# A change to a kernel

A Trainium2 kernel in raw Bass. Each change is traced through the code before it is run; then its result is given, and at the end why.

## The inputs

From the reference program:

~~~python
kernel_name = 'mk_vit_tower_d1_tok_img1024_r4_b50127'
~~~

The reference program's inputs, by name, type and shape:

~~~text
x: float32 [64, 3, 96, 96]
L0_tok_W: float32 [256, 768]
L0_tok_b: float32 [256]
L0_tok_class_token: float32 [1, 1, 256]
L0_tok_pos_embedding: float32 [1, 37, 256]
L0_attn_Wq: float32 [256, 256]
L0_attn_bq: float32 [256]
L0_attn_Wk: float32 [256, 256]
L0_attn_bk: float32 [256]
L0_attn_Wv: float32 [256, 256]
L0_attn_bv: float32 [256]
L0_attn_Wo: float32 [256, 256]
L0_attn_bo: float32 [256]
L0_attn_R: float32 [16, 16]
L0_ffn_rms_w: float32 [256]
L0_ffn_gate_w: float32 [8, 256]
L0_ffn_W1: float32 [8, 256, 1024]
L0_ffn_b1: float32 [8, 1024]
L0_ffn_W2: float32 [8, 1024, 256]
L0_ffn_b2: float32 [8, 256]
~~~

## The kernel

This version passes the check below. Parts that the changes do not touch are left out, as marked.

~~~python
from contextlib import ExitStack
import concourse.bass as bass
from concourse import mybir
F32 = mybir.dt.float32
F32R = mybir.dt.float32r
I32 = mybir.dt.int32
ALU = mybir.AluOpType
ACT = mybir.ActivationFunctionType
AX = mybir.AxisListType
P = 128
IMGS, N = 64, 37
T = IMGS * N
NT = -(-T // P)
D = 256
KD = D // P
PIX = 768
KP = PIX // P
HD = 16
GI = 8
NG = IMGS // GI
GC = GI * N
SL = 64
NE, FF = 8, 1024
KF = FF // P
NS = (T + NE * (P - 1)) // P
LN_EPS, RMS_EPS, Z_EPS = 1e-5, 1e-6, 1e-8
KB = 1024
def pipeline(eng, n, skew, body, first=None, by=2):
    lo = first or (skew + 1 + by) // by * by
    hi = n // by * by
    for i in range(lo):
        body(i, i % by)
    with eng.Fori(lo // by, hi // by) as j:
        for u in range(by):
            body(by * j + u, u)
    for i in range(hi, n + skew):
        body(i, i % by)
def inside(i, n):
    return not isinstance(i, int) or 0 <= i < n
def after(eng, sem, count):
    if not isinstance(count, int) or count > 0:
        eng.wait_ge(sem, count)
def settle(eng, sem, count, settled, value):
    if not isinstance(count, int):
        eng.wait_ge(settled, value)
    eng.wait_ge(sem, count)
def vit_kernel(nc, xin, w_all, Rm, tok_b, cls_tok, pos, small_d, bo, W1, b1, W2, b2, consts, ids, out):
    with ExitStack() as ctx:
        def at(name, shape, dt, offset):
            return nc.alloc_sbuf_tensor_at(name, shape, dt, offset=offset)
        def sem(name):
            return ctx.enter_context(nc.semaphore(name))
        arena_bytes = 212832
        base = -(-nc.sbuf_base // 32) * 32
        ctx.enter_context(nc.sbuf_tensor("arena", [P, arena_bytes // 4], F32))
        class Region:
            def __init__(self, start, end):
                self.at, self.end = start, end
            def put(self, name, shape, dt):
                size = 4
                for s in shape[1:]:
                    size *= s
                size = -(-size // 32) * 32
                t = at(name, shape, dt, base + self.at)
                self.at += size
                assert self.at <= self.end, (name, self.at, self.end)
                return t
        EB = 4 * (KD * FF + KF * D)
        wff = at("wff", [P, NE, KD * FF + KF * D], F32, base)
        WEMB = KP * D
        WQKV = 3 * KD * D
# ... lines 72 to 83 left out
        late1 = Region(6 * EB, top0)
        w_raw = late1.put("w_raw", [P, WEMB + WQKV + KD * D], F32)
        x_lo = [late1.put(f"x_lo{p}", [P, KP, P], F32R) for p in range(2)]
        x_raw += [late1.put(f"x_raw{p}", [P, KP + 1, P], F32) for p in range(2, 4)]
# ... lines 88 to 97 left out
        ident, mask = cst[:, 0:P], cst[:, P:2 * P]
        upper, ones = cst[:, 2 * P:3 * P], cst[:, 3 * P:4 * P]
        iota = cst[:, 4 * P:5 * P]
        valid = cst[:, 5 * P:5 * P + 1]
# ... lines 102 to 132 left out
        ph2 = Region(bias_start, work_start)
        wq_hi = ph2.put("wq_hi", [P, 3, KD, D], F32R)
        wq_lo = ph2.put("wq_lo", [P, 3, KD, D], F32R)
        blk = ph2.put("blk", [P, P], F32)
        r_hi = ph2.put("r_hi", [P, P], F32R)
        r_lo = ph2.put("r_lo", [P, P], F32R)
        q_hi = ph2.put("q_hi", [P, KD, GC], F32R)
        q_lo = ph2.put("q_lo", [P, KD, GC], F32R)
# ... lines 141 to 144 left out
        work = Region(work_start, arena_bytes)
        wo_hi = work.put("wo_hi", [P, KD, D], F32R)
        wo_lo = work.put("wo_lo", [P, KD, D], F32R)
        bo_split = work.put("bo_split", [P, D], F32R)
        ones_r = work.put("ones_r", [P, P], F32R)
        work2 = Region(work.at, arena_bytes)
        rbd_raw = ph2.put("rbd_raw", [P, P], F32)
        bo_raw = work2.put("bo_raw", [P, D], F32)
        bo_tmp = work2.put("bo_tmp", [P, D], F32R)
        kv_t = [work2.put(f"kv_t{r}", [P, 4 * P], F32) for r in range(2)]
        qp = [work2.put("qp0", [P, KD, GC], F32), mid.put("qp1", [P, KD, GC], F32)]
# ... lines 156 to 162 left out
        R = NE * NT
# ... lines 164 to 184 left out
        actT = [ffn_a.put(f"actT{p}", [P, KF, P], F32) for p in range(2)]
        h2c = [ffn_a.put(f"h2c{p}", [P, D], F32) for p in range(2)]
        y_sb = ffn_a.put("y_sb", [P, D], F32)
        row = [ffn_b.put(f"row{p}", [P, D + 2], F32) for p in range(2)]
        x_sb = [ffn_b.put(f"x_sb{p}", [P, D], F32) for p in range(2)]
        xT = [ffn_b.put(f"xT{p}", [P, KD, P], F32) for p in range(2)]
        o_sb = [ffn_b.put(f"o_sb{p}", [P, D], F32) for p in range(2)]
        bank = [ctx.enter_context(nc.psum_tensor(f"bank{i}", [P, 2, 512], F32)) for i in range(4)]
        def bk(i):
            return bank[i // 2][:, i % 2, :]
        rows_d = nc.dram_tensor("rows_scratch", [NT * P, D + 2], F32).ap()
        out_rows = out.rearrange("b n d -> (b n) d")
        s = {}
        for name in (
            "w_in0 w_in1 w_rest_in tab_in cst_in zeroed w_emb_hi w_emb_lo w_hi w_split tab_sum tab_hi tab_lo tab_done blk_done rbd_zero r_in "
            "x_in0 x_in1 x_in2 x_in3 x_hi_ready x_lo_ready emb_half emb_mm h_ready bn_done var_ready std_ready rstd_ready xhat_ready "
            "xhat_T xn_hi_ready xn_lo_ready tail_zero bo_hi bo_ready "
            "v_mm q_mm k_mm v_ready q_hi_ready q_lo_ready sq_ready k_hi_ready k_lo_ready sk_ready fq_mm fk_mm "
            "qp_ready kp_ready pair_T pair_ready kv_mm kv_ready z_ready s_mm o_mm s_copied out_ready "
            "oh_ready ol_ready wo_mm h2_bn h2_mv h2_std h2_rstd h2_kept mr_saved g_ready h2_saved gate_done gT_mm gT_ready logits_mm "
            "rt rt_act rt_pe st_hot_ready hot_ready hot_mm payload_ready payload_pool gather_table tables "
            "wff_in bias_in "
            "gi_ready si_ready row_in0 row_in1 x_ready row_copied x_T xT_ready s1_mm pre_act act_ready act_T actT_a actT_b s2_mm y_ready o_ready "
            "o_saved0 o_saved1"
        ).split():
            s[name] = sem(name)
        S = type("S", (), s)
        x_in = [S.x_in0, S.x_in1, S.x_in2, S.x_in3]
        row_in, o_saved = [S.row_in0, S.row_in1], [S.o_saved0, S.o_saved1]
        block = ctx.enter_context(nc.Block())
        QC = WEMB + WQKV
        CST = 16 * 5
        WO_BANK = (0, 1, 5, 6)
        HB = KP // 2
        @block.sync
        def _(sp):
            def load_x(i, p):
                after(sp, S.x_lo_ready, 2 * (i - 3))
                sp.dma_start(x_raw[p][:], xin[bass.ds(i, 1)].rearrange("a p k t -> (a p) k t")
                             if not isinstance(i, int) else xin[i]).then_inc(x_in[p], 16)
            wh = HB * D
            sp.dma_start(w_raw[:, 0:wh], w_all[:, 0:wh]).then_inc(S.w_in0, 16)
            load_x(0, 0)
            sp.dma_start(w_raw[:, wh:WEMB], w_all[:, wh:WEMB]).then_inc(S.w_in1, 16)
            for o in (0, 64):
                sp.dma_start(tab_raw[o:o + N, :], pos[0]).then_inc(S.tab_in, 16)
                sp.dma_start(tab_add[o:o + 1, :], cls_tok[0]).then_inc(S.tab_in, 16)
                sp.dma_start(tab_add[o + 1:o + N, :], tok_b[None, :].broadcast_to([N - 1, D])).then_inc(S.tab_in, 16)
            load_x(1, 1)
            sp.dma_start(cst[:], consts).then_inc(S.cst_in, 16)
            sp.dma_start(small[:], small_d).then_inc(S.cst_in, 16)
            sp.dma_start(id1[:], ids).then_inc(S.cst_in, 16)
            for o in (0, 64):
                sp.dma_start(bo_raw[o:o + 1, :], bo[None, :]).then_inc(S.cst_in, 16)
            sp.dma_start(w_raw[:, WEMB:], w_all[:, WEMB:]).then_inc(S.w_rest_in, 16)
            sp.wait_ge(S.rbd_zero, 1)
            for h in range(P // HD):
                sp.dma_start(rbd_raw[h * HD:(h + 1) * HD, h * HD:(h + 1) * HD], Rm).then_inc(S.r_in, 16)
            load_x(2, 2)
            load_x(3, 3)
            with sp.Fori(1, NT // 4) as j:
                for p in range(4):
                    load_x(4 * j + p, p)
            for i in range(NT // 4 * 4, NT):
                load_x(i, i % 4)
            def load_expert(e, done):
                sp.dma_start(wff[:, e, 0:KD * FF].rearrange("p (k f) -> p k f", k=KD),
                             W1[e].rearrange("(k p) f -> p k f", p=P)).then_inc(done, 16)
                sp.dma_start(wff[:, e, KD * FF:].rearrange("p (k d) -> p k d", k=KF),
                             W2[e].rearrange("(k p) d -> p k d", p=P)).then_inc(done, 16)
            sp.wait_ge(S.xn_lo_ready, NT)
            load_expert(0, S.wff_in)
            load_expert(1, S.wff_in)
            load_expert(5, S.wff_in)
            sp.wait_ge(S.out_ready, NG)
            for e in range(2, 5):
                load_expert(e, S.wff_in)
            pair = NE // 4
            for c in range(5):
                i, n = 4 * c, min(4, NT - 4 * c)
                sp.wait_ge(S.h2_kept, i + n)
                sp.dma_start(rows_d[i * P:(i + n) * P, 0:D].rearrange("(i p) d -> p i d", p=P),
                             h_tok[:, i:i + n, :]).then_inc(S.h2_saved, 16)
                if c < 4:
                    sp.dma_start(b1_bc[:, c * pair:(c + 1) * pair, :],
                                 b1[None, c * pair:(c + 1) * pair].broadcast_to([P, pair, FF])).then_inc(S.bias_in, 16)
            sp.wait_ge(S.g_ready, NT)
            sp.dma_start(rows_d[:, D:].rearrange("(i p) d -> p i d", p=P), mr[:]).then_inc(S.mr_saved, 16)
            sp.dma_start(b2_bc[:], b2[None].broadcast_to([P, NE, D])).then_inc(S.bias_in, 16)
            sp.wait_ge(S.logits_mm, NT)
# ... lines 275 to 277 left out
        def _(pool):
            nc.gpsimd.memset(rbd_raw[:], 0.0).then_inc(S.rbd_zero, 1)
            for p in range(2):
                nc.gpsimd.memset(kp[p][:, :, :, N:], 0.0).then_inc(S.zeroed, 1)
# ... lines 282 to 286 left out
            nc.gpsimd.memset(eps_z[:], Z_EPS).then_inc(S.zeroed, 1)
            def body(i, p):
                for h in range(2):
                    settle(pool, S.x_hi_ready, 2 * i + h + 1, S.cst_in, CST)
                    after(pool, S.emb_mm if h else S.emb_half, i - 1)
                    ks = slice(h * HB, h * HB + HB)
                    nc.gpsimd.tensor_tensor(x_lo[p % 2][:, ks, :], x_raw[p][:, ks, :], x_hi[p % 2][:, ks, :].bitcast(F32),
                                            ALU.subtract).then_inc(S.x_lo_ready, 1)
            pipeline(pool, NT, 0, body, by=4)
            pool.wait_ge(S.xn_lo_ready, NT)
            nc.gpsimd.memset(vt[0][:, :, :, N:], 0.0).then_inc(S.tail_zero, 1)
            nc.gpsimd.memset(outT[:, :, T:], 0.0).then_inc(S.tail_zero, 1)
            def low_out(i, p):
                settle(pool, S.oh_ready, i + 1, S.cst_in, CST)
                after(pool, S.wo_mm, i - 3)
                nc.gpsimd.tensor_tensor(ol[p][:], outT[:, :, bass.ds(i * P, P)], oh[p][:].bitcast(F32),
                                        ALU.subtract).then_inc(S.ol_ready, 1)
            pipeline(pool, NT, 0, low_out, by=4)
            pool.wait_ge(S.st_hot_ready, 1)
            for c, val in ((0, id1[:]), (2, t19_2[:])):
                nc.gpsimd.tensor_tensor(payload[:, :, c, :], st_hot[:], val[:, :, None].broadcast_to([P, NT, NS]),
                                        ALU.mult).then_inc(S.payload_pool, 1)
            pool.wait_ge(S.h2_saved, 16 * 5)
            pool.wait_ge(S.mr_saved, 16)
            def gather(t, p):
                pool.wait_ge(S.gather_table, 1)
                after(pool, S.x_ready, t - 1)
                after(pool, S.row_copied, t - 1)
                after(pool, row_in[p], 16 * (t // 2))
                nc.gpsimd.tensor_copy(gi[p][:], gidx[:, bass.ds(t, 1)]).then_inc(S.gi_ready, 1)
                pool.wait_ge(S.gi_ready, t + 1)
                nc.gpsimd.tensor_tensor(spare[:], spare[:], spare[:], ALU.add)
                nc.gpsimd.indirect_dma_start(
                    row[p][:], None, rows_d, bass.IndirectOffsetOnAxis(ap=gi[p][:, 0:1], axis=0)
                ).then_inc(row_in[p], 16)
            def scatter(t, p):
                if isinstance(t, int):
                    pool.wait_ge(S.tables, 1)
                settle(pool, S.o_ready, t + 1, S.tables, 1)
                after(pool, o_saved[p], 16 * (t // 2))
                nc.gpsimd.tensor_copy(si[p][:], sidx[:, bass.ds(t, 1)]).then_inc(S.si_ready, 1)
                pool.wait_ge(S.si_ready, t + 1)
                nc.gpsimd.tensor_tensor(spare[:], spare[:], spare[:], ALU.add)
                nc.gpsimd.indirect_dma_start(
                    out_rows, bass.IndirectOffsetOnAxis(ap=si[p][:, 0:1], axis=0), o_sb[p][:], None,
                    bounds_check=T - 1, oob_is_err=False).then_inc(o_saved[p], 16)
            def body4(t, p):
                if inside(t, NS):
                    gather(t, p)
                if inside(t - 3, NS):
                    scatter(t - 3, 1 - p)
            pipeline(pool, NS, 3, body4)
            pool.wait_ge(S.o_saved0, 16 * (NS // 2))
            pool.wait_ge(S.o_saved1, 16 * (NS // 2))
        @block.scalar
        def _(act):
            def w_half(h):
                act.wait_ge(S.w_in1 if h else S.w_in0, 16)
                nc.scalar.copy(wemb_hi[:, h * HB:(h + 1) * HB, :].rearrange("p k d -> p (k d)"),
                               w_raw[:, h * HB * D:(h + 1) * HB * D]).then_inc(S.w_emb_hi, 1)
            w_half(0)
            def body(i, p):
                if inside(i, NT):
                    act.wait_ge(x_in[p], 16 * (i // 4 + 1))
                    for h in range(2):
                        after(act, S.emb_mm if h else S.emb_half, i - 1)
                        ks = slice(HB, KP + 1) if h else slice(0, HB)
                        nc.scalar.copy(x_hi[p % 2][:, ks, :], x_raw[p][:, ks, :]).then_inc(S.x_hi_ready, 1)
                    if isinstance(i, int) and i == 0:
                        w_half(1)
                    if isinstance(i, int) and i == 1:
                        act.wait_ge(S.zeroed, 5)
                j = i - 2
                if inside(j, NT):
                    act.wait_ge(S.var_ready, j + 1)
                    nc.scalar.activation(std[:, p % 2:p % 2 + 1], mvt[p % 2][:, 1:2], ACT.Sqrt,
                                         bias=eps_ln[:, 0:1]).then_inc(S.std_ready, 1)
                j = i - 3
                if inside(j, NT):
                    act.wait_ge(S.xhat_T, j + 1)
                    nc.scalar.copy(xn_hi[:, :, bass.ds(j * P, P)],
                                   bk(3 - p % 2)[:, 0:D].rearrange("p (k t) -> p k t", k=KD)).then_inc(S.xn_hi_ready, 1)
                if isinstance(i, int) and i == 2:
                    act.wait_ge(S.w_rest_in, 16)
                    nc.scalar.copy(wq_hi[:].rearrange("p a k d -> p (a k d)"), w_raw[:, WEMB:QC]).then_inc(S.w_hi, 1)
                    nc.scalar.copy(wo_hi[:].rearrange("p k d -> p (k d)"), w_raw[:, QC:]).then_inc(S.w_hi, 1)
                    act.wait_ge(S.r_in, 16 * (P // HD))
                    nc.scalar.mul(r_hi[:], rbd_raw[:], 0.25).then_inc(S.w_hi, 1)
            pipeline(act, NT, 3, body, 4, 4)
            def proj(g, mm, pair, hi, hi_ready, sq, sq_ready, bias_row, free):
                act.wait_ge(mm, g + 1)
                after(act, free, g)
                for m in range(KD):
                    ins = nc.scalar.activation(hi[:, m, :], bank[pair][:, m, 0:GC], ACT.Identity,
                                               bias=b_c[:, bias_row, m:m + 1])
                ins.then_inc(hi_ready, 1)
                for m in range(KD):
                    ins = nc.scalar.activation(sq[:, m, :], bank[pair][:, m, 0:GC], ACT.Square,
                                               bias=b_c[:, bias_row, m:m + 1])
                ins.then_inc(sq_ready, 1)
            def pairs(g, js):
                for j in js:
                    act.wait_ge(S.pair_T, 4 * g + j + 1)
                    after(act, S.kv_mm, 4 * g + j - 1)
                    nc.scalar.copy(kv_t[j % 2][:], bk(6 + j % 2)).then_inc(S.pair_ready, 1)
            def attend(i, p):
                g, h = i, i - 1
                if inside(h, NG):
                    act.wait_ge(S.s_mm, h + 1)
                    after(act, S.out_ready, h)
                    nc.scalar.activation(s_sb[:], bank[3][:, :, 0:GC], ACT.Identity, bias=eps_z[:, 0:1],
                                         scale=-2.0 * HD).then_inc(S.s_copied, 1)
                    pairs(h, (0, 1))
                if inside(g, NG):
                    proj(g, S.q_mm, 0, q_hi, S.q_hi_ready, s_q, S.sq_ready, 0, S.fq_mm)
                    proj(g, S.k_mm, 1, k_hi, S.k_hi_ready, s_k, S.sk_ready, 1, S.fk_mm)
                if inside(h, NG):
                    pairs(h, (2, 3))
                if inside(g, NG):
# ... lines 406 to 410 left out
                    nc.scalar.activation(kp[p][:, :, :, 0:N], bank[1][:, :, 0:GC].rearrange("p m (b t) -> p m b t", b=GI),
                                         ACT.Exp).then_inc(S.kp_ready, 1)
            pipeline(act, NG, 1, attend, 2)
            def residual(i, p):
                q = p % 2
                if inside(i, NT):
                    after(act, S.wo_mm, i - 3)
                    nc.scalar.copy(oh[p][:], outT[:, :, bass.ds(i * P, P)]).then_inc(S.oh_ready, 1)
                j = i - 2
                if inside(j, NT):
                    act.wait_ge(S.h2_bn, j + 1)
                    nc.scalar.copy(h_tok[:, bass.ds(j, 1), :].rearrange("p a d -> p (a d)"),
                                   bk(WO_BANK[(p + 2) % 4])[:, 0:D]).then_inc(S.h2_kept, 1)
                    act.wait_ge(S.h2_mv, j + 1)
# ... lines 425 to 427 left out
                if inside(j, NT):
                    act.wait_ge(S.gT_mm, j + 1)
                    nc.scalar.copy(gT[1 - q][:].rearrange("p k t -> p (k t)"), bk(3 - q)[:, 0:D]).then_inc(S.gT_ready, 1)
            act.wait_ge(S.out_ready, NG)
            act.wait_ge(S.tail_zero, 2)
            pipeline(act, NT, 3, residual, 4, 4)
            act.wait_ge(S.rt, 3)
            nc.scalar.activation(rt2[:], rt1[:], ACT.Exp).then_inc(S.rt_act, 1)
            def body4(i, p):
                q = 1 - p
                t = i - 3
                if inside(t, NS):
                    act.wait_ge(S.act_T, t + 1)
                    after(act, S.s2_mm, t - 1)
                    nc.scalar.copy(actT[q][:, 0:KF // 2, :].rearrange("p k t -> p (k t)"), bk(4)).then_inc(S.actT_a, 1)
                t = i - 2
                if inside(t, NS):
# ... lines 445 to 447 left out
                if inside(t, NS):
                    act.wait_ge(S.x_T, t + 1)
                    after(act, S.s1_mm, t - 1)
                    for k in range(KD):
                        ins = nc.scalar.mul(xT[q][:, k, :], bk(6)[:, k * P:(k + 1) * P], rms_c[:, k:k + 1])
                    ins.then_inc(S.xT_ready, 1)
            act.wait_ge(S.tables, 1)
            pipeline(act, NS, 3, body4)
        @block.vector
        def _(dve):
            V = nc.vector
            V.memset(tab[:].bitcast(F32), 0.0).then_inc(S.tab_done, 1)
            for h in range(2):
                dve.wait_ge(S.w_emb_hi, h + 1)
                V.tensor_tensor(wemb_lo[:, h * HB:(h + 1) * HB, :].rearrange("p k d -> p (k d)"),
                                w_raw[:, h * HB * D:(h + 1) * HB * D],
                                wemb_hi[:, h * HB:(h + 1) * HB, :].rearrange("p k d -> p (k d)").bitcast(F32),
                                ALU.subtract).then_inc(S.w_emb_lo, 1)
            dve.wait_ge(S.tab_in, 96)
            for o in (0, 64):
# ... lines 468 to 474 left out
            V.tensor_tensor(tab[64:64 + N, :], tab_raw[64:64 + N, :], tab_tmp[64:64 + N, :].bitcast(F32),
                            ALU.subtract).then_inc(S.tab_done, 1)
            dve.wait_ge(S.cst_in, CST)
            V.tensor_scalar(blk[:], mask, -0.5 / HD, None, ALU.mult).then_inc(S.blk_done, 1)
            V.tensor_tensor(gate_rms[:], gate_sb, rms_c[:, :, None].broadcast_to([P, KD, NE]), ALU.mult).then_inc(S.gate_done, 1)
            def body(i, p):
                j = i - 1
                if inside(j, NT):
                    dve.wait_ge(S.emb_mm, j + 1)
                    V.tensor_copy(h_tok[:, bass.ds(j, 1), :].rearrange("p a d -> p (a d)"),
                                  bk(1 - p)[:, 0:D]).then_inc(S.h_ready, 1)
                    V.bn_stats(bn[1 - p][:], bk(1 - p)[:, 0:D]).then_inc(S.bn_done, 1)
                    settle(dve, S.bn_done, j + 1, S.cst_in, CST)
                    V.bn_aggr(mvt[1 - p][:], bn[1 - p][:]).then_inc(S.var_ready, 1)
                j = i - 2
                if inside(j, NT):
                    dve.wait_ge(S.std_ready, j + 1)
                    V.reciprocal(rstd[:, p:p + 1], std[:, p:p + 1]).then_inc(S.rstd_ready, 1)
                    dve.wait_ge(S.rstd_ready, j + 1)
                    dve.wait_ge(S.h_ready, j + 1)
                    after(dve, S.xhat_T, j - 1)
                    V.tensor_scalar(xhat[p][:], h_tok[:, bass.ds(j, 1), :].rearrange("p a d -> p (a d)"),
                                    mvt[p][:, 0:1], rstd[:, p:p + 1],
                                    ALU.subtract, ALU.mult).then_inc(S.xhat_ready, 1)
                j = i - 3
                if inside(j, NT):
                    dve.wait_ge(S.xn_hi_ready, j + 1)
                    V.tensor_tensor(xn_lo[:, :, bass.ds(j * P, P)],
                                    bk(3 - p)[:, 0:D].rearrange("p (k t) -> p k t", k=KD),
                                    xn_hi[:, :, bass.ds(j * P, P)].bitcast(F32), ALU.subtract).then_inc(S.xn_lo_ready, 1)
                if isinstance(i, int) and i == 2:
                    dve.wait_ge(S.w_hi, 3)
                    V.tensor_tensor(wq_lo[:].rearrange("p a k d -> p (a k d)"), w_raw[:, WEMB:QC],
                                    wq_hi[:].rearrange("p a k d -> p (a k d)").bitcast(F32), ALU.subtract)
                    V.tensor_tensor(wo_lo[:].rearrange("p k d -> p (k d)"), w_raw[:, QC:],
                                    wo_hi[:].rearrange("p k d -> p (k d)").bitcast(F32), ALU.subtract)
                    V.scalar_tensor_tensor(r_lo[:], rbd_raw[:], 0.25, r_hi[:].bitcast(F32), ALU.mult,
                                           ALU.subtract).then_inc(S.w_split, 1)
                    V.tensor_copy(ones_r[:], ones)
                    V.memset(bo_split[:].bitcast(F32), 0.0).then_inc(S.bo_hi, 1)
                    dve.wait_ge(S.bo_hi, 1)
                    V.tensor_copy(bo_split[0:1, :], bo_raw[0:1, :])
                    V.tensor_copy(bo_tmp[64:65, :], bo_raw[64:65, :]).then_inc(S.bo_hi, 1)
                    dve.wait_ge(S.bo_hi, 2)
                    V.tensor_tensor(bo_split[64:65, :], bo_raw[64:65, :], bo_tmp[64:65, :].bitcast(F32),
                                    ALU.subtract).then_inc(S.bo_ready, 1)
            pipeline(dve, NT, 3, body)
            def low_part(g, pair, bias_row, hi, hi_ready, other, lo, lo_ready, free):
                dve.wait_ge(hi_ready, g + 1)
                dve.wait_ge(other, g + 1)
                after(dve, free, g)
                for m in range(KD):
                    ins = V.scalar_tensor_tensor(lo[:, m, :], bank[pair][:, m, 0:GC], b_c[:, bias_row, m:m + 1],
                                                 hi[:, m, :].bitcast(F32), ALU.add, ALU.subtract)
                ins.then_inc(lo_ready, 1)
            def mask_kv(g, p, half_i):
                dve.wait_ge(S.kv_mm, 4 * g + 2 * half_i + 2)
                after(dve, S.o_mm, g)
                for u in range(2):
                    ins = V.tensor_tensor(kv_sb[:, half_i, u, :].rearrange("p (a c) -> p a c", a=4),
                                          bk(4 + u).rearrange("p (a c) -> p a c", a=4),
                                          mask[:, None, :].broadcast_to([P, 4, P]), ALU.mult)
                ins.then_inc(S.kv_ready, 1)
            def attend(i, p):
                g, h = i, i - 1
                if inside(h, NG):
                    dve.wait_ge(S.s_copied, h + 1)
                    V.reciprocal(s_sb[:], s_sb[:]).then_inc(S.z_ready, 1)
                if inside(g, NG):
                    dve.wait_ge(S.v_mm, g + 1)
                    after(dve, S.pair_T, 4 * (g - 1))
                    for m in range(KD):
                        ins = V.tensor_scalar(vt[p][:, m, :, 0:N], bank[2][:, m, 0:GC].rearrange("p (b t) -> p b t", b=GI), b_c[:, 2, m:m + 1], None, ALU.add)
                    ins.then_inc(S.v_ready, 1)
                    low_part(g, 0, 0, q_hi, S.q_hi_ready, S.sq_ready, q_lo, S.q_lo_ready, S.fq_mm)
                if inside(h, NG):
                    mask_kv(h, 1 - p, 0)
                if inside(g, NG):
                    low_part(g, 1, 1, k_hi, S.k_hi_ready, S.sk_ready, k_lo, S.k_lo_ready, S.fk_mm)
                if inside(h, NG):
# ... lines 555 to 557 left out
                    V.tensor_tensor(outT[:, :, bass.ds(h * GC, GC)], bank[2][:, :, 0:GC], s_sb[:],
                                    ALU.mult).then_inc(S.out_ready, 1)
            dve.wait_ge(S.tail_zero, 2)
            pipeline(dve, NG, 1, attend, 2)
            def stats(i, p):
                q = p % 2
# ... lines 564 to 570 left out
                if inside(j, NT):
# ... lines 572 to 577 left out
                    V.tensor_scalar(g_tok[q][:], h_tok[:, bass.ds(j, 1), :].rearrange("p a d -> p (a d)"),
                                    mvt[q][:, 0:1], mvt[q][:, 1:2],
                                    ALU.subtract, ALU.mult).then_inc(S.g_ready, 1)
            pipeline(dve, NT, 2, stats, 4, 4)
            def it(x):
                return x[:, None, :].broadcast_to([P, NE, NT])
            def ex(x):
                return x[:, :, None].broadcast_to([P, NE, NT])
            tiles_last = "p e i -> p i e"
            flat = "p e i -> p (e i)"
            done = {}
            def r(name, ins):
                done[name] = len(done) + 1
                ins.then_inc(S.rt, 1)
            def need(name):
                dve.wait_ge(S.rt, done[name])
# ... lines 594 to 598 left out
            r("is_max", V.tensor_tensor(onehot[:], logit_ei, it(mx), ALU.is_equal))
            r("below", V.tensor_tensor(rt1[:], logit_ei, it(mx), ALU.subtract))
            prio = iota[:, NE:0:-1]
            need("is_max")
            r("prio", V.tensor_tensor(onehot[:], onehot[:], ex(prio), ALU.mult))
            need("prio")
            r("first", V.tensor_reduce(t19[0][:], onehot[:].rearrange(tiles_last), AX.X, ALU.max))
            need("first")
            r("onehot", V.tensor_tensor(onehot[:], it(t19[0]), ex(prio), ALU.is_equal))
            need("onehot")
            r("valid", V.tensor_scalar(onehot[:, :, NT - 1], onehot[:, :, NT - 1], valid, None, ALU.mult))
            dve.wait_ge(S.rt_act, 1)
            r("sum", V.tensor_reduce(t19[1][:], rt2[:].rearrange(tiles_last), AX.X, ALU.add))
# ... lines 612 to 616 left out
            r("scan", V.tensor_tensor_scan(rt1[:].rearrange(flat), unit[:], tot[:].rearrange(flat), 0.0,
                                           ALU.mult, ALU.add))
            need("score")
            r("score_valid", V.tensor_scalar(t19[1][:, NT - 1:NT], t19[1][:, NT - 1:NT], valid, None, ALU.mult))
            need("scan")
            r("before", V.tensor_tensor(tot[:], rt1[:], tot[:], ALU.subtract))
            need("score_valid")
            r("score_hi", V.tensor_copy(sc_hi[:], t19[1][:]))
            need("before")
            r("tokens", V.tensor_tensor(t8[0][:], rt1[:, :, NT - 1], tot[:, :, 0], ALU.subtract))
            need("tokens")
            r("rank", V.tensor_tensor(rt1[:].rearrange(flat), bk(5)[:, 0:R], tot[:].rearrange(flat), ALU.add))
            r("round", V.tensor_scalar(t8i[:], t8[0][:], float(P - 1), None, ALU.add))
            r("score_lo", V.tensor_tensor(t19_2[:], t19[1][:], sc_hi[:].bitcast(F32), ALU.subtract))
            need("round")
            r("shift", V.tensor_scalar(t8i[:], t8i[:], 7, None, ALU.arith_shift_right))
            need("shift")
            r("tiles", V.tensor_copy(t8[1][:], t8i[:]))
            need("tiles")
            r("ends", V.tensor_tensor_scan(t8[2][:], unit[:, 0:NE], t8[1][:], 0.0, ALU.mult, ALU.add))
            need("ends")
            r("starts", V.tensor_tensor(t8[3][:], t8[2][:], t8[1][:], ALU.subtract))
            need("starts")
            r("offset", V.scalar_tensor_tensor(t8[4][:], t8[3][:], float(P), tot[:, :, 0], ALU.mult, ALU.subtract))
            need("offset")
            r("slots", V.tensor_tensor(rt1[:], rt1[:], ex(t8[4]), ALU.add))
            need("slots")
            r("own", V.tensor_tensor(rt1[:], rt1[:], onehot[:], ALU.mult))
            need("own")
            r("slot", V.tensor_reduce(t19[3][:], rt1[:].rearrange(tiles_last), AX.X, ALU.add))
# ... lines 647 to 660 left out
            for a, b in ((0, NT // 2), (NT // 2, NT)):
                V.tensor_tensor(sp_hot[:, a:b, :], iota[:, None, :].broadcast_to([P, b - a, P]),
                                t19[5][:, a:b, None].broadcast_to([P, b - a, P]), ALU.is_equal).then_inc(S.hot_ready, 1)
                if a == 0:
                    dve.wait_ge(S.st_hot_ready, 1)
                    V.tensor_tensor(payload[:, :, 1, :], st_hot[:], sc_hi[:].bitcast(F32)[:, :, None].broadcast_to([P, NT, NS]),
                                    ALU.mult).then_inc(S.payload_ready, 1)
            r("passed", V.tensor_tensor(cmp26[:], iota[:, 0:NS, None].broadcast_to([P, NS, NE]),
                                        t8[2][:, None, :].broadcast_to([P, NS, NE]), ALU.is_ge))
# ... lines 670 to 681 left out
            def body4(i, p):
# ... lines 683 to 699 left out
                if inside(t, NS):
# ... lines 701 to 706 left out
                    V.scalar_tensor_tensor(o_sb[q][:], y_sb[:], slot_score[:, bass.ds(t, 1)], h2c[q][:],
                                           ALU.mult, ALU.add).then_inc(S.o_ready, 1)
                t = i - 1
                if inside(t, NS):
# ... lines 711 to 713 left out
                if inside(i, NS):
                    dve.wait_ge(row_in[p], 16 * (i // 2 + 1))
                    after(dve, S.x_T, i - 1)
                    V.tensor_scalar(x_sb[p][:], row[p][:, 0:D], row[p][:, D:D + 1], row[p][:, D + 1:D + 2],
                                    ALU.subtract, ALU.mult).then_inc(S.x_ready, 1)
            dve.wait_ge(S.tables, 1)
            pipeline(dve, NS, 3, body4)
        @block.tensor
        def _(pe):
            def mm(o, lhsT, rhs, first, last):
                return nc.tensor.matmul(o, lhsT, rhs, start=first, stop=last, skip_group_check=True)
            def mm3(o, w, x, first, last):
                mm(o, w[1], x[0], first, False)
                mm(o, w[0], x[1], False, False)
                return mm(o, w[0], x[0], False, last)
            def stage1(i, p):
                if inside(i, NT):
                    after(pe, S.h_ready, i - 1)
                    after(pe, S.bn_done, i - 1)
                    for k in range(KP):
                        if k % HB == 0:
                            pe.wait_ge(S.x_lo_ready, 2 * i + k // HB + 1)
                            if isinstance(i, int) and i == 0:
                                pe.wait_ge(S.w_emb_lo, k // HB + 1)
                        ins = mm3(bk(p)[:, 0:D], (x_hi[p][:, k, :], x_lo[p][:, k, :]),
                                  (wemb_hi[:, k, :], wemb_lo[:, k, :]), k == 0, False)
                        if k == HB - 1:
                            ins.then_inc(S.emb_half, 1)
                    if isinstance(i, int) and i == 0:
                        pe.wait_ge(S.tab_done, 2)
                    mm(bk(p)[:, 0:D], x_hi[p][:, KP, :], tab[:], False, True).then_inc(S.emb_mm, 1)
                j = i - 2
                if inside(j, NT):
# ... lines 747 to 750 left out
                    ins.then_inc(S.xhat_T, 1)
            pipeline(pe, NT, 2, stage1)
            def project(g, which, pair):
                for m in range(KD):
                    for k in range(KD):
                        ins = mm3(bank[pair][:, m, 0:GC],
                                  (wq_hi[:, which, k, m * P:(m + 1) * P], wq_lo[:, which, k, m * P:(m + 1) * P]),
                                  (xn_hi[:, k, bass.ds(g * GC, GC)], xn_lo[:, k, bass.ds(g * GC, GC)]),
                                  k == 0, k == KD - 1)
                return ins
            def feature(g, pair, hi, lo, sq):
                for m in range(KD):
                    mm3(bank[pair][:, m, 0:GC], (r_hi[:], r_lo[:]), (hi[:, m, :], lo[:, m, :]), True, False)
                    ins = mm(bank[pair][:, m, 0:GC], blk[:], sq[:, m, :], False, True)
                return ins
            def pair_T(g, p, j):
                pe.wait_ge(S.kp_ready, g + 1)
                pe.wait_ge(S.v_ready, g + 1)
                after(pe, S.pair_ready, 4 * g + j - 1)
                if j < 2:
                    pe.wait_ge(S.s_copied, g + 1)
                o = bk(6 + j % 2)
                for c, buf in enumerate((vt[p], kp[p])):
                    for m in range(KD):
                        ins = nc.tensor.transpose(o[:, (2 * c + m) * P:(2 * c + m + 1) * P], buf[:, m, 2 * j:2 * j + 2, :].rearrange("p b t -> p (b t)"),
                                                  ident)
                ins.then_inc(S.pair_T, 1)
            def pair_kv(g, j):
                pe.wait_ge(S.pair_ready, 4 * g + j + 1)
                if j == 2:
                    pe.wait_ge(S.kv_ready, 2 * g + 1)
                for u in range(2):
                    for m in range(KD):
                        ins = mm(bk(4 + u)[:, ((j % 2) * 2 + m) * P:((j % 2) * 2 + m + 1) * P],
                                 kv_t[j % 2][64 * u:64 * u + N, (2 + m) * P:(3 + m) * P],
                                 kv_t[j % 2][64 * u:64 * u + N, m * P:(m + 1) * P], True, True)
                ins.then_inc(S.kv_mm, 1)
            def attend(i, p):
# ... lines 789 to 802 left out
                    after(pe, S.qp_ready, g)
                    project(g, 0, 0).then_inc(S.q_mm, 1)
                    after(pe, S.kp_ready, g)
                    project(g, 1, 1).then_inc(S.k_mm, 1)
                if inside(h, NG):
                    if inside(g, NG):
                        pe.wait_ge(S.v_ready, g + 1)
                    else:
                        pe.wait_ge(S.out_ready, h)
                    pair_kv(h, 0)
                    pair_kv(h, 1)
                    pair_T(h, ph, 2)
                    pair_T(h, ph, 3)
                if inside(g, NG):
                    pe.wait_ge(S.q_lo_ready, g + 1)
                    feature(g, 0, q_hi, q_lo, s_q).then_inc(S.fq_mm, 1)
                if inside(h, NG):
                    pair_kv(h, 2)
                    pair_kv(h, 3)
                if inside(g, NG):
                    pe.wait_ge(S.k_lo_ready, g + 1)
                    feature(g, 1, k_hi, k_lo, s_k).then_inc(S.fk_mm, 1)
                if inside(h, NG):
                    pe.wait_ge(S.kv_ready, 2 * h + 2)
                    for b in range(GI):
                        for m in range(KD):
                            c = (b // 2 % 2) * 2 * P + m * P
                            ins = mm(bk(4 + m)[:, b * N:(b + 1) * N], kv_sb[:, b // 4, b % 2, c:c + P],
                                     qp[ph][:, m, b * N:(b + 1) * N], True, True)
                    ins.then_inc(S.o_mm, 1)
            pe.wait_ge(S.w_split, 1)
            pe.wait_ge(S.blk_done, 1)
            pe.wait_ge(S.xn_lo_ready, NT)
            pipeline(pe, NG, 1, attend, 2)
            def residual(i, p):
                q = p % 2
                if inside(i, NT):
                    after(pe, S.h2_kept, i - 3)
                    o = bk(WO_BANK[p])[:, 0:D]
                    mm(o, ident, h_tok[:, bass.ds(i, 1), :].rearrange("p a d -> p (a d)"), True, False)
                    mm(o, ones_r[:], bo_split[:], False, False)
                    pe.wait_ge(S.ol_ready, i + 1)
                    for m in range(KD):
                        ins = mm3(o, (oh[p][:, m, :], ol[p][:, m, :]), (wo_hi[:, m, :], wo_lo[:, m, :]),
                                  False, m == KD - 1)
                    ins.then_inc(S.wo_mm, 1)
                j = i - 2
                if inside(j, NT):
                    pe.wait_ge(S.g_ready, j + 1)
                    after(pe, S.gT_ready, j - 1)
                    for k in range(KD):
                        ins = nc.tensor.transpose(bk(2 + q)[:, k * P:(k + 1) * P], g_tok[q][:, k * P:(k + 1) * P], ident)
                    ins.then_inc(S.gT_mm, 1)
                j = i - 3
                if inside(j, NT):
                    pe.wait_ge(S.gT_ready, j + 1)
                    for k in range(KD):
                        ins = mm(bk(4)[:, bass.ds(j * NE, NE)], gT[1 - q][:, k, :], gate_rms[:, k, :], k == 0, k == KD - 1)
                    ins.then_inc(S.logits_mm, 1)
            pe.wait_ge(S.bo_ready, 1)
            pe.wait_ge(S.gate_done, 1)
            pe.wait_ge(S.out_ready, NG)
            pipeline(pe, NT, 3, residual, 4, 4)
            pe.wait_ge(S.rt, 7)
            mm(bk(5)[:, 0:R], upper, onehot[:].rearrange("p e i -> p (e i)"), True, True)
            mm(bk(6)[:, 0:R], ones, onehot[:].rearrange("p e i -> p (e i)"), True, True).then_inc(S.rt_pe, 1)
            pe.wait_ge(S.payload_ready, 1)
            pe.wait_ge(S.payload_pool, 2)
            for i in range(NT):
                if i in (0, NT // 2):
                    pe.wait_ge(S.hot_ready, 1 if i == 0 else 2)
                mm(bk(7)[:, 0:3 * NS], sp_hot[:, i, :], payload[:, i, :, :].rearrange("p c s -> p (c s)"),
                   i == 0, i == NT - 1).then_inc(S.hot_mm, 1)
            def x_T(t, p):
                pe.wait_ge(S.x_ready, t + 1)
                after(pe, S.xT_ready, t)
                for k in range(KD):
                    ins = nc.tensor.transpose(bk(6)[:, k * P:(k + 1) * P], x_sb[p][:, k * P:(k + 1) * P], ident)
                ins.then_inc(S.x_T, 1)
            def weights(e, start, n):
                return wff[:, bass.ds(e, 1), start:start + n].rearrange("p a n -> p (a n)")
            def body4(i, p):
                q = 1 - p
# ... lines 886 to 895 left out
                if inside(t, NS):
                    e = pe.value_load(e_tile[0:1, bass.ds(t, 1)], min_val=0, max_val=NE - 1)
                    if isinstance(t, int) and t == 0:
                        pe.wait_ge(S.wff_in, 16 * 2 * NE)
                    pe.wait_ge(S.xT_ready, t + 1)
# ... lines 901 to 918 left out
            pe.wait_ge(S.tables, 1)
            pipeline(pe, NS, 3, body4)
def kernel(**inputs):
    import numpy as np
# ... lines 923 to 925 left out
    def blocks(w):
        k, m = w.shape
        return np.ascontiguousarray(w.reshape(k // P, P, m).transpose(1, 0, 2).reshape(P, -1))
    x = np.asarray(inputs["x"])
    patches = np.zeros((PIX, IMGS, N), x.dtype)
# ... lines 931 to 940 left out
    w_all = np.concatenate([blocks(np.asarray(inputs[n]).T) for n in
                            ("L0_tok_W", "L0_attn_Wq", "L0_attn_Wk", "L0_attn_Wv", "L0_attn_Wo")], axis=1)
    head = np.arange(P) // HD
    consts = np.concatenate([
        np.eye(P, dtype=f), (head[:, None] == head[None, :]).astype(f),
        (np.arange(P)[:, None] < np.arange(P)[None, :]).astype(f), np.ones((P, P), f),
        np.tile(np.arange(P, dtype=f), (P, 1)),
        np.tile((np.arange(P) < T - (NT - 1) * P).astype(f)[:, None], (1, 2))], axis=1)
# ... lines 949 to 962 left out
    args = [nc.dram_tensor(k, v.shape, mybir.dt.from_np(v.dtype), kind="ExternalInput").ap() for k, v in arrays.items()]
    out = nc.dram_tensor("out", (IMGS, N, D), F32, kind="ExternalOutput").ap()
# ... lines 965 to 968 left out
~~~

## The check

Each version is built for the chip and then run in the instruction-level simulator with its race detector on. The run must end, and the outputs must be finite and agree with the reference within bounds. A version can fail by a data race, a semaphore race, a deadlock, NaN or inf, wrong values, a read of memory that it has not written, or a refusal by the build. The simulator fills memory that was never written with NaN and refuses most reads of bytes that still belong to an earlier tile.

## Change 1, to the kernel above

~~~diff
--- before.py
+++ after.py
@@ -212,7 +212,9 @@
         x_in = [S.x_in0, S.x_in1, S.x_in2, S.x_in3]
         row_in, o_saved = [S.row_in0, S.row_in1], [S.o_saved0, S.o_saved1]
         block = ctx.enter_context(nc.Block())
-        QC = WEMB + WQKV
+        PIECES = [2, 3, NT - 3, NT - 2]
+        def piece(wq, wo, c):
+            return wq[:, c, :, :].rearrange("p k d -> p (k d)") if c < 3 else wo[:].rearrange("p k d -> p (k d)")
         CST = 16 * 5
         WO_BANK = (0, 1, 5, 6)
         HB = KP // 2
@@ -231,7 +233,9 @@
                 sp.dma_start(tab_add[o:o + 1, :], cls_tok[0]).then_inc(S.tab_in, 16)
                 sp.dma_start(tab_add[o + 1:o + N, :], tok_b[None, :].broadcast_to([N - 1, D])).then_inc(S.tab_in, 16)
             load_x(1, 1)
+            load_x(2, 2)
             sp.dma_start(cst[:], consts).then_inc(S.cst_in, 16)
+            load_x(3, 3)
             sp.dma_start(small[:], small_d).then_inc(S.cst_in, 16)
             sp.dma_start(id1[:], ids).then_inc(S.cst_in, 16)
             for o in (0, 64):
@@ -240,8 +244,6 @@
             sp.wait_ge(S.rbd_zero, 1)
             for h in range(P // HD):
                 sp.dma_start(rbd_raw[h * HD:(h + 1) * HD, h * HD:(h + 1) * HD], Rm).then_inc(S.r_in, 16)
-            load_x(2, 2)
-            load_x(3, 3)
             with sp.Fori(1, NT // 4) as j:
                 for p in range(4):
                     load_x(4 * j + p, p)
@@ -366,12 +368,13 @@
                     act.wait_ge(S.xhat_T, j + 1)
                     nc.scalar.copy(xn_hi[:, :, bass.ds(j * P, P)],
                                    bk(3 - p % 2)[:, 0:D].rearrange("p (k t) -> p k t", k=KD)).then_inc(S.xn_hi_ready, 1)
-                if isinstance(i, int) and i == 2:
+                if isinstance(i, int) and i in PIECES:
                     act.wait_ge(S.w_rest_in, 16)
-                    nc.scalar.copy(wq_hi[:].rearrange("p a k d -> p (a k d)"), w_raw[:, WEMB:QC]).then_inc(S.w_hi, 1)
-                    nc.scalar.copy(wo_hi[:].rearrange("p k d -> p (k d)"), w_raw[:, QC:]).then_inc(S.w_hi, 1)
-                    act.wait_ge(S.r_in, 16 * (P // HD))
-                    nc.scalar.mul(r_hi[:], rbd_raw[:], 0.25).then_inc(S.w_hi, 1)
+                    c = PIECES.index(i)
+                    nc.scalar.copy(piece(wq_hi, wo_hi, c), w_raw[:, WEMB + c * KD * D:WEMB + (c + 1) * KD * D]).then_inc(S.w_hi, 1)
+                    if c == 3:
+                        act.wait_ge(S.r_in, 16 * (P // HD))
+                        nc.scalar.mul(r_hi[:], rbd_raw[:], 0.25).then_inc(S.w_hi, 1)
             pipeline(act, NT, 3, body, 4, 4)
             def proj(g, mm, pair, hi, hi_ready, sq, sq_ready, bias_row, free):
                 act.wait_ge(mm, g + 1)
@@ -502,23 +505,24 @@
                     V.tensor_tensor(xn_lo[:, :, bass.ds(j * P, P)],
                                     bk(3 - p)[:, 0:D].rearrange("p (k t) -> p k t", k=KD),
                                     xn_hi[:, :, bass.ds(j * P, P)].bitcast(F32), ALU.subtract).then_inc(S.xn_lo_ready, 1)
-                if isinstance(i, int) and i == 2:
-                    dve.wait_ge(S.w_hi, 3)
-                    V.tensor_tensor(wq_lo[:].rearrange("p a k d -> p (a k d)"), w_raw[:, WEMB:QC],
-                                    wq_hi[:].rearrange("p a k d -> p (a k d)").bitcast(F32), ALU.subtract)
-                    V.tensor_tensor(wo_lo[:].rearrange("p k d -> p (k d)"), w_raw[:, QC:],
-                                    wo_hi[:].rearrange("p k d -> p (k d)").bitcast(F32), ALU.subtract)
-                    V.scalar_tensor_tensor(r_lo[:], rbd_raw[:], 0.25, r_hi[:].bitcast(F32), ALU.mult,
-                                           ALU.subtract).then_inc(S.w_split, 1)
-                    V.tensor_copy(ones_r[:], ones)
-                    V.memset(bo_split[:].bitcast(F32), 0.0).then_inc(S.bo_hi, 1)
-                    dve.wait_ge(S.bo_hi, 1)
-                    V.tensor_copy(bo_split[0:1, :], bo_raw[0:1, :])
-                    V.tensor_copy(bo_tmp[64:65, :], bo_raw[64:65, :]).then_inc(S.bo_hi, 1)
-                    dve.wait_ge(S.bo_hi, 2)
-                    V.tensor_tensor(bo_split[64:65, :], bo_raw[64:65, :], bo_tmp[64:65, :].bitcast(F32),
-                                    ALU.subtract).then_inc(S.bo_ready, 1)
-            pipeline(dve, NT, 3, body)
+                if isinstance(i, int) and i - 1 in PIECES:
+                    c = PIECES.index(i - 1)
+                    dve.wait_ge(S.w_hi, c + 1)
+                    V.tensor_tensor(piece(wq_lo, wo_lo, c), w_raw[:, WEMB + c * KD * D:WEMB + (c + 1) * KD * D],
+                                    piece(wq_hi, wo_hi, c).bitcast(F32), ALU.subtract).then_inc(S.w_split, 1)
+                    if c == 3:
+                        dve.wait_ge(S.w_hi, 5)
+                        V.scalar_tensor_tensor(r_lo[:], rbd_raw[:], 0.25, r_hi[:].bitcast(F32), ALU.mult,
+                                               ALU.subtract).then_inc(S.w_split, 1)
+            pipeline(dve, NT, 3, body, 4)
+            V.tensor_copy(ones_r[:], ones)
+            V.memset(bo_split[:].bitcast(F32), 0.0).then_inc(S.bo_hi, 1)
+            dve.wait_ge(S.bo_hi, 1)
+            V.tensor_copy(bo_split[0:1, :], bo_raw[0:1, :])
+            V.tensor_copy(bo_tmp[64:65, :], bo_raw[64:65, :]).then_inc(S.bo_hi, 1)
+            dve.wait_ge(S.bo_hi, 2)
+            V.tensor_tensor(bo_split[64:65, :], bo_raw[64:65, :], bo_tmp[64:65, :].bitcast(F32),
+                            ALU.subtract).then_inc(S.bo_ready, 1)
             def low_part(g, pair, bias_row, hi, hi_ready, other, lo, lo_ready, free):
                 dve.wait_ge(hi_ready, g + 1)
                 dve.wait_ge(other, g + 1)
@@ -830,7 +834,7 @@
                             ins = mm(bk(4 + m)[:, b * N:(b + 1) * N], kv_sb[:, b // 4, b % 2, c:c + P],
                                      qp[ph][:, m, b * N:(b + 1) * N], True, True)
                     ins.then_inc(S.o_mm, 1)
-            pe.wait_ge(S.w_split, 1)
+            pe.wait_ge(S.w_split, 5)
             pe.wait_ge(S.blk_done, 1)
             pe.wait_ge(S.xn_lo_ready, NT)
             pipeline(pe, NG, 1, attend, 2)
~~~

### Trace

1. Hunks in order.
 - Setup: `QC` removed; `PIECES = [2, 3, NT - 3, NT - 2]` and a helper `piece` added, selecting `wq[:, c]` or `wo`.
 - SP: `load_x(2, 2)` and `load_x(3, 3)` move up, before and after the `cst` load; buffers `x_raw[2]`, `x_raw[3]`, semaphores `x_in2`, `x_in3`.
 - ACT: the one block at `i == 2` becomes four pieces at `i in PIECES`, writing `wq_hi`, `wo_hi`, then `r_hi`; semaphore `w_hi`.
 - DVE: the block at `i == 2` becomes pieces at `i - 1 in PIECES`, writing `wq_lo`, `wo_lo`, `r_lo`; semaphore `w_split`. The call becomes `pipeline(dve, NT, 3, body, 4)`. The `ones_r` and `bo_split` work moves after that pipeline.
 - PE: `pe.wait_ge(S.w_split, 1)` becomes `5`.

2. Constants. T = 64 * 37 = 2368, and 2368 / 128 = 18.5, so NT = 19. PIECES = [2, 3, 16, 17]. KP = 6, KD = 2, D = 256, WEMB = 1536, WQKV = 1536. Piece c reads `w_raw` columns 1536 + 512c to 2048 + 512c. Pieces 0 to 2 cover 1536 to 3072, and piece 3 covers 3072 to 3584, which is the width WEMB + WQKV + KD * D. `piece(wq, wo, c)` for c < 3 gives [P, 512], and `wo` flattens to [P, 512]; shapes match. `QC` was used only in the removed ACT and DVE lines as far as printed; a use in an omitted line cannot be excluded, but none is visible.

3. SP order. Does the early `load_x(2)` or `load_x(3)` overwrite anything? `after(sp, S.x_lo_ready, 2 * (i - 3))` gives -2 and 0, so neither waits. The targets are `x_raw[2]` and `x_raw[3]`, each put in `late1` after `w_raw` and `x_lo`, so they are separate bytes in that region, and this is their first write. The later loop starts at i = 4 with a wait for 2. `x_in[p]` reaches 16 at the first load whatever its place on the queue, and ACT waits `16 * (i // 4 + 1)`. The `rbd_zero` wait still precedes the `rbd_raw` DMAs. This hunk holds up.

4. ACT trips. `pipeline(act, NT, 3, body, 4, 4)`: lo = 4, hi = 19 // 4 * 4 = 16. Python integers are 0 to 3; `Fori(1, 4)` covers 4 to 15 with i symbolic; then integers 16 to 21.
 - i = 2: c = 0, waits `w_rest_in` 16, `w_hi` becomes 1.
 - i = 3: c = 1, `w_hi` 2.
 - middle trip, i = 8: symbolic, the `isinstance` test is false, no piece.
 - i = 16: c = 2, `w_hi` 3.
 - i = 17: c = 3, `w_hi` 4, then the `r_in` wait for 128 and `r_hi`, `w_hi` 5.
 All four pieces are integers here, so `w_hi` ends at 5.

5. DVE trips. The signature is `pipeline(eng, n, skew, body, first=None, by=2)`, so the new call has first = 4 and by = 2. `lo = first or ...` = 4, and hi = 19 // 2 * 2 = 18. Integers are 0 to 3; then `eng.Fori(2, 9)` runs `body(2 * j + u, u)` for 4 to 17 with i built from the loop register; then integers 18 to 21. The test is `isinstance(i, int) and i - 1 in PIECES`, that is i in 3, 4, 17, 18.
 - i = 3: integer, c = 0, waits `w_hi` 1, `w_split` becomes 1.
 - i = 4: first trip of the `Fori` (j = 2, u = 0), symbolic. Is the piece emitted? No: `isinstance(i, int)` is false while the body is traced.
 - i = 17: last trip of the `Fori` (j = 8, u = 1), symbolic, no piece.
 - i = 18: integer, c = 3, waits `w_hi` 4, writes `wo_lo`, `w_split` 2; then waits `w_hi` 5, writes `r_lo`, `w_split` 3.
 So pieces 1 and 2 of `wq_lo` are never written, and the final count is 3.

6. Could the loop variable be a Python integer, so that i = 4 and 17 count? The helper `inside` branches on `not isinstance(i, int)`, `after` and `settle` branch on `not isinstance(count, int)`, and `load_x` picks `bass.ds(i, 1)` for a symbolic i. Moreover one traced body serves all trips of a `Fori`, so a piece for i = 4 alone could not be emitted there. The answer is no.

7. Who else raises `w_split`? In the printed lines, only the two DVE increments inside this block. PE then meets `pe.wait_ge(S.w_split, 5)` before `pipeline(pe, NG, 1, attend, 2)`. With 3 as the maximum the wait is never met. An omitted DVE or other line raising it would be needed; the old wait of 1 was served by the removed line alone, so no omitted contribution is implied.

8. What follows from that wait. PE never issues `q_mm` or `v_mm`. DVE leaves its pipeline, does the `bo_split` work, and stops in `attend` at `dve.wait_ge(S.v_mm, 1)` after `tail_zero`. ACT stops at `act.wait_ge(mm, g + 1)` in `proj`. SP stops at `sp.wait_ge(S.out_ready, NG)`, and Pool at `oh_ready`. All are waiting on PE, directly or through another engine.

9. Does anything fail before that point? Besides counts that the DVE body raises, stage 1 on PE needs `x_lo_ready`, `w_emb_lo` and `tab_done`, none of which the hunk touches. Could the staggered waits form an earlier cycle? DVE at i = 3 waits `w_hi` 1, raised by ACT at i = 2 after `w_rest_in`, which needs SP only; SP's preceding loads carry no waits. DVE at i = 18 waits `w_hi` 5, raised by ACT at i = 17, which needs `var_ready` 16 (DVE trip 16) and `xhat_T` 15, all earlier. No earlier cycle there. With lo = 4, the first symbolic trip has i - 3 = 1, so every `inside` that returns True is really inside, and the last symbolic i = 17 is below NT.

10. The new data accesses on the way. Each DVE piece reads `wq_hi` or `wo_hi` after the matching `w_hi` count, which ACT raises on completion of in-order pieces. `r_lo` waits `w_hi` 5. The moved `bo_split` chain keeps its `bo_hi` waits 1 and 2, and `bo_raw` and `ones` were covered by `cst_in` before the pipeline. It now runs after `xn_lo_ready` can reach 19, beside expert loads 0, 1 and 5 and the Pool memsets of `vt[0]` and `outT`; `bo_raw` and `bo_tmp` lie in `work2`, separate from expert 5's slot, which ends at 6 * EB. Where `vt` and `outT` lie is left out (lines 72 to 83 and 88 to 97). No overlap is shown.

11. Weighing. The unmet wait in step 7 is certain on every schedule. The unwritten halves of `wq_lo` would be read by `project`, but PE never gets past the wait to read them, so that fault is masked. The forecast is a hang: PE waits on `w_split` for 5 while only 3 increments exist.

Verdict before the run: it deadlocks (chance of passing: 2 in 100).

### Result

The version deadlocked.

~~~text
DeadlockException: Deadlock detected!
simulate(): machine quiescent with 23 timeline(s) still parked — deadlock:
  core 0 I-1477: parked on SemWait { wait: SyncWait { sync_type: semaphore, id: 137, ant_name: Some("v_mm"), wait_mode: sem_ge_imm, wait_value: Some(1), wait_reg: None }, receive_overhead_ns: 7 }
  core 0 I-2536: parked on SemWait { wait: SyncWait { sync_type: semaphore, id: 109, ant_name: Some("w_split"), wait_mode: sem_ge_imm, wait_value: Some(5), wait_reg: None }, receive_overhead_ns: 12 }
  core 0 I-278: parked on SemWait { wait: SyncWait { sync_type: semaphore, id: 159, ant_name: Some("out_ready"), wait_mode: sem_ge_imm, wait_value: Some(8), wait_reg: None }, receive_overhead_ns: 0 }
  core 0 I-432: parked on SemWait { wait: SyncWait { sync_type: semaphore, id: 160, ant_name: Some("oh_ready"), wait_mode: sem_ge_imm, wait_value: Some(1), wait_reg: None }, receive_overhead_ns: 35 }
  core 0 I-895: parked on SemWait { wait: SyncWait { sync_type: semaphore, id: 138, ant_name: Some("q_mm"), wait_mode: sem_ge_imm, wait_value: Some(1), wait_reg: None }, receive_overhead_ns: 8 }
[cut]
~~~

## Trying a fix

Step 5 found it: `w_split` is parked on 5 with three increments, since DVE trips 4 and 17 are symbolic. A repair needs four integer DVE trips: the default `first` gives 0 to 5, and `PIECES` ending in 17, 18 gives 18, 19. The message is cut.

~~~diff
--- before.py
+++ after.py
@@ -213,5 +213,5 @@
         row_in, o_saved = [S.row_in0, S.row_in1], [S.o_saved0, S.o_saved1]
         block = ctx.enter_context(nc.Block())
-        PIECES = [2, 3, NT - 3, NT - 2]
+        PIECES = [2, 3, NT - 2, NT - 1]
         def piece(wq, wo, c):
             return wq[:, c, :, :].rearrange("p k d -> p (k d)") if c < 3 else wo[:].rearrange("p k d -> p (k d)")
@@ -515,5 +515,5 @@
                         V.scalar_tensor_tensor(r_lo[:], rbd_raw[:], 0.25, r_hi[:].bitcast(F32), ALU.mult,
                                                ALU.subtract).then_inc(S.w_split, 1)
-            pipeline(dve, NT, 3, body, 4)
+            pipeline(dve, NT, 3, body)
             V.tensor_copy(ones_r[:], ones)
             V.memset(bo_split[:].bitcast(F32), 0.0).then_inc(S.bo_hi, 1)
~~~

ACT emits its pieces at integer trips 2, 3, 17 and 18; DVE emits its own at 3, 4, 18 and 19, outside its loop over 6 to 17. That gives four increments plus `r_lo`, so `w_split` reaches 5. ACT trip 18 needs `var_ready` 17 from DVE trip 17, so no cycle forms. The remaining risk is the delayed `bo_split` work, whose neighbours in SBUF are partly left out. Chance of passing: 88 in 100.

The patched version passed the check.

The run confirms that `w_split` reaches 5 and that the delayed `bo_split` work, whose neighbours the forecast left open, does no harm in the simulator; the patched version was not run on a chip. It cures the fault. Its price is that the DVE loop begins at trip 6 instead of 4 and that pieces 2 and 3 come one trip later. Neither hunk was tested alone. DVE trips 3, 18, 19 and 20 in a list of their own should also serve.

## Why change 1 failed

The code decides the rule: a `Fori` body is traced once with a symbolic i, so work tied to one integer trip is emitted only outside the loop, and the arguments of each engine's `pipeline` call set where that is. The original block sat at `i == 2`, below lo on both engines. A chip would hang too; the Trainium skill's page on debugging hangs lists an unsatisfiable semaphore wait as a cause.

The trace in hindsight. The forecast was right. Step 5 decided it, with step 7's count. One phrase is false: step 11 speaks of "the unwritten halves of `wq_lo`"; pieces 1 and 2 are two of its three parts. The masked fault named there is not in the patched version, which emits every piece.

The result settles step 8: all five parked engines stand where it placed them. It also settles the doubt in step 7 about an omitted line raising `w_split`, since the wait stayed unmet.

Step 10 calls `bo_raw` and `bo_tmp` separate from expert 5's slot, but `work_start` is not printed, so that rests on left-out lines. The passing run of the patched version, which keeps the `bo_split` work after the pipeline, showed no conflict there.

To carry over. When one-time work is placed at particular trips of a software pipeline under `isinstance(i, int)`, compute lo and hi from the arguments of each engine's own `pipeline` call (`n`, `by`, and `first` or the `skew`), check that every such trip falls outside the `Fori`, and count the increments against the final wait.
